# A change to a kernel

A Trainium2 kernel in raw Bass. Each change is traced through the code before it is run; then its result is given, and at the end why.

## The inputs

From the reference program:

~~~python
kernel_name = 'mk_adj_preln_d1_adj_r2_580e47'
_drawn_inputs = setup_inputs
def setup_inputs(seed: int=0):
    np.random.seed(seed)
    _w = jnp.asarray
    def _rec_inputs():
        import jax
        import jax.numpy as jnp
        _gk = jax.random.key(seed)
        x = -9.806e-05 + 1 * jax.random.normal(jax.random.fold_in(_gk, 1), (2048, 128), jnp.float32)
        _a = jax.random.bernoulli(jax.random.fold_in(_gk, 2), 0.0078125, (2048, 2048))
        _a = jnp.logical_or(_a, jnp.eye(2048, dtype=bool))
        _af = _a.astype(jnp.float32)
        _af = _af * jax.random.uniform(jax.random.fold_in(_gk, 3), (2048, 2048), jnp.float32, 0.05, 1)
        adj = _af
        return (x, adj)
    x, adj = _rec_inputs()
    def _L0_gnn_setup():
        import jax, jax.numpy as jnp
        import numpy as np
        N_NODE = 2048
        N_FEA_IN = 128
        N_FEA_OUT = 128
        key = jax.random.key(seed)
        k_x, k_a, k_w, k_att = jax.random.split(key, 4)
        stdv_w = 1.0 / np.sqrt(N_FEA_OUT)
        stdv_a = 1.0 / np.sqrt(2 * N_FEA_OUT)
        X = jax.random.normal(k_x, (N_NODE, N_FEA_IN), dtype=jnp.float32)
        A = jax.random.uniform(k_a, (N_NODE, N_NODE), dtype=jnp.float32)
        W = jax.random.uniform(k_w, (N_FEA_IN, N_FEA_OUT), minval=-stdv_w, maxval=stdv_w, dtype=jnp.float32)
        a = jax.random.uniform(k_att, (1, 2 * N_FEA_OUT), minval=-stdv_a, maxval=stdv_a, dtype=jnp.float32)
        return {'X': X, 'A': A, 'W': W, 'a': a}
    _L0_gnn_all = _L0_gnn_setup()
    _L0_gnn_in = {k: v for k, v in _L0_gnn_all.items() if k in ('W', 'a')}
    del _L0_gnn_all
    return {'x': x, 'adj': adj, 'L0_gnn_W': _L0_gnn_in['W'], 'L0_gnn_a': _L0_gnn_in['a']}
def setup_inputs(seed=0):
    import zlib
    import numpy as np
    out = dict(_drawn_inputs(seed))
    spreads = {}
    factors = {}
    for name, (base, spread) in spreads.items():
        noise = np.random.default_rng([zlib.crc32(name.encode()), seed]).standard_normal(out[name].shape)
        drawn = base * np.exp(spread * noise) if base else spread * noise
        out[name] = jnp.asarray(drawn.astype(out[name].dtype))
    for name, factor in factors.items():
        out[name] = (out[name] * factor).astype(out[name].dtype)
    return out
~~~

## The kernel

This version passes the check below. Parts that the changes do not touch are left out, as marked.

~~~python
from contextlib import ExitStack
import concourse.bass as bass
from concourse import mybir
ALU = mybir.AluOpType
ACT = mybir.ActivationFunctionType
AX_X = mybir.AxisListType.X
F32 = mybir.dt.float32
BF16 = mybir.dt.bfloat16
U32 = mybir.dt.uint32
I32 = mybir.dt.int32
P = 128
SLOPE = 0.01
STEEP = 1.0 - SLOPE
EPS = 1e-5
CH = 512
TINY = 1e-19
def build_gnn(nc, x, adj, w, a, out):
    N, FI = x.shape
    FO = w.shape[1]
    assert FI == P and FO == P and N % (4 * CH) == 0
    T = N // P
    C = N // CH
    G = CH // P
    FA = FO + 2
    COL_C, COL_S, COL_W, FX = FO, FO + 1, FO + 2, FO + 3
    R = P - 2
    S = (N + R * T) // R
    assert S == 2 * T
    LAG = 2
    WARM_PICK = 24
    XW_B = 3
    XW_BANKS = -(-T // XW_B)
    RANK_FROM = 11
    RING = 4
    H = N // 2
    x_rows = x.rearrange("(t p) f -> p t f", p=P)
    out_rows = out.rearrange("(t p) f -> p t f", p=P)
    a_halves = a.rearrange("o (h f) -> (o h) f", h=2)
    with ExitStack() as ctx:
        def sb(name, shape, dt=F32):
            return ctx.enter_context(nc.sbuf_tensor(name, shape, dt))
        def sem(name):
            return ctx.enter_context(nc.semaphore(name))
        adj_t_dram = nc.dram_tensor("adj_t_dram", (N + 2 * T, N), F32, kind="Internal").ap()
        adj_t_rows = adj_t_dram[0:N, :].rearrange("(t p) i -> p t i", p=P)
        table_dram = nc.dram_tensor("table_dram", (N, FX), F32, kind="Internal").ap()
        ps = ctx.enter_context(nc.psum_tensor("ps", [P, 8, CH], F32))
        big = sb("big", [P, T, N])
        ring = sb("ring", [P, RING, N])
        row_bc = sb("row_bc", [P, N])
        reg_w = sb("reg_w", [P, N])
        reg_sq = sb("reg_sq", [P, N])
        reg_n = sb("reg_n", [P, N])
        table = sb("table", [P, T, FX])
# ... lines 55 to 59 left out
        diag = reg_sq[:, :].rearrange("p (t r) -> p t r", r=P)
# ... lines 61 to 65 left out
        def temp(*shape):
            n = 1
            for d in shape:
                n *= d
            at = used[0]
            used[0] += n
            assert used[0] <= N
            v = reg_n[:, at:at + n]
            if len(shape) == 2:
                v = v.rearrange("p (a b) -> p a b", b=shape[1])
            return v
        ident = sb("ident", [P, P])
        ones = sb("ones", [P, P])
        fold = sb("fold", [P, 2 * T])
        zeros = sb("zeros", [P, CH], BF16)
        ones_short = sb("ones_short", [P, 2], BF16)
        w_aug = sb("w_aug", [P, FA])
        iota_step = sb("iota_step", [P, S])
        iota_tile = sb("iota_tile", [P, T])
        iota_chunk = sb("iota_chunk", [P, T])
        node = sb("node", [P, T])
# ... lines 87 to 94 left out
        shift = sb("shift", [P, 2])
        eps_col = sb("eps_col", [P, 2])
        counts = sb("counts", [P, 2, T])
        rank = sb("rank", [P, T])
        rank_u = sb("rank_u", [P, T], U32)
        slot_idx = sb("slot_idx", [P, S], U32)
        slot_gp = sb("slot_gp", [P, S])
        slot_p = sb("slot_p", [P, S])
        block_of = sb("block_of", [P, S])
        block_int = sb("block_int", [P, S], I32)
        goes_on = sb("goes_on", [P, S])
        den_now = sb("den_now", [P, 2, P])
        xw_now = sb("xw_now", [P, RING, FO])
        before, after, iota_row, w_rep = [xw_now[:, k, :] for k in range(4)]
        bound_in = temp(T)
        member_ext = temp(T, T + 1)
        member = temp(T, T)
        member_flat = member.rearrange("p a b -> p (a b)")
        carry_w = temp(T, 2 * T)
        in_step = reg_sq[:, 0:T * S].rearrange("p (t s) -> p t s", s=S)
        pick_step = reg_sq[:, T * S:4 * T * S].rearrange("p (t n) -> p t n", n=3 * S)
        w_t = den_now[:, 0, :]
        a_in = den_now[0:2, 1, :]
        stats = row_bc[:, 0:6 * T].rearrange("p (t n) -> p t n", n=6)
        mean_var = row_bc[:, 6 * T:8 * T].rearrange("p (t n) -> p t n", n=2)
        std = row_bc[:, 8 * T:9 * T]
        rstd = row_bc[:, 9 * T:10 * T]
        PAD = T // 2
        totals = [ring[:, 3, CH + k * (PAD + T) * T:CH + (k + 1) * (PAD + T) * T].rearrange("p (t b) -> p t b", b=T)
                  for k in range(2)]
        wide = ring[:, 3, N - 2 * CH + 256:N - CH + 256].rearrange("p (s b) -> p s b", b=T)
        tied = den_now[:, 0, :].bitcast(BF16)
        carry_parts = ring[:, 0, :]
# ... lines 128 to 130 left out
        att_sum = ring[:, 2, :].rearrange("p (t f) -> p t f", f=P)
# ... lines 132 to 140 left out
        (ld_x, ld_w, ld_a, ident_zero, consts, tri_ok, w_turned, w_turned_sb, wa_done, wa_sb, std_ok, var_ok, norm_ok,
         h_turned, h_sb, xw_done, xw_sb, c_diag_ok, bc_done, bc_sb_dve, bc_sb_act, zeros_ok,
         compared_ok, later_counted, adj_turned, adj_sb, dve_step,
         smax_ok, exps_ok, w_in_table, rank_ok, table_stored, table_loaded, bound_in_ok, bound_done, prefix_done, weights_ok,
         fold_ok, carry_done, carry_parts_ok, fold_done, carry_sb_ok, carry_stored, pick_ok, pick_done, slots_ok, diag_ok, w_bc_done, w_bc_ok,
         den_ok, num_done, num_added, squared, logged, recip_ok, numer_ok, signed_ok, att_ok,
         xw_now_ok, att_used, x_loaded, sum_t_sb, sum_turned, sum_sb, prod_done, prod_sb, prod_turned,
         res_ok) = [sems[n] for n in names]
        ld_adj = [sem(f"ld_adj{s}") for s in range(RING)]
        adj_t_stored = [sem("adj_t_stored0"), sem("adj_t_stored1")]
        gathered = [sem(f"gathered{s}") for s in range(RING)]
        reloaded = [sem(f"reloaded{t}") for t in range(T)]
        stored = [sem("stored0"), sem("stored1")]
        STEP_T = 2
        PIECES = 2 * T // STEP_T
        block = ctx.enter_context(nc.Block())
        @block.sync
        def _(sp):
            sp.dma_start(x_sb, x_rows).then_inc(ld_x, 16)
            sp.dma_start(w_aug[:, 0:FO], w).then_inc(ld_w, 16)
            sp.dma_start(a_in, a_halves).then_inc(ld_a, 16)
            for r in range(T):
                s = r % RING
                if r >= RING:
                    sp.wait_ge(adj_turned, (r - RING + 1) * C)
                sp.dma_start(ring[:, s, :], adj[r * P:(r + 1) * P, :]).then_inc(ld_adj[s], 16)
            for k in range(PIECES):
                half, t = k // (PIECES // 2), k % (PIECES // 2) * STEP_T
                if t == 0:
                    sp.wait_ge(adj_sb, (half + 1) * T * C // 2)
                if k >= 2:
                    sp.wait_ge(adj_t_stored[k % 2], 16 * (k // 2))
                sp.dma_start(adj_t_rows[:, t:t + STEP_T, half * H:(half + 1) * H],
                             big[:, t:t + STEP_T, half * H:(half + 1) * H]).then_inc(adj_t_stored[k % 2], 16)
            for t in range(T):
                sp.wait_ge(att_used, t * C + C)
                sp.dma_start(big[:, t, :], adj_t_dram[t * P:(t + 1) * P, :]).then_inc(reloaded[t], 16)
            sp.wait_ge(num_done, S * C)
            sp.dma_start(x_again, x_rows).then_inc(x_loaded, 16)
            for c in range(C):
                sp.wait_ge(res_ok, c + 1)
                sp.dma_start(out_rows[:, c * G:(c + 1) * G, :], result[:, c % 2]).then_inc(stored[c % 2], 16)
            for s in range(2):
                sp.wait_ge(stored[s], 16 * C // 2)
        @block.gpsimd
        def _(pool):
            nc.gpsimd.memset(ident[:], 0.0).then_inc(ident_zero, 1)
            nc.gpsimd.memset(ones[:], 1.0).then_inc(ident_zero, 1)
            pool.wait_ge(ident_zero, 2)
            nc.gpsimd.affine_select(out=ident[:], in_=ident[:], compare_op=ALU.not_equal, fill=1.0, base=0,
                                    pattern=[[-1, P]], channel_multiplier=1).then_inc(consts, 1)
            nc.gpsimd.affine_select(out=before, in_=ones[:], compare_op=ALU.is_gt, fill=0.0, base=0,
                                    pattern=[[1, P]], channel_multiplier=-1).then_inc(tri_ok, 1)
            nc.gpsimd.affine_select(out=after, in_=ones[:], compare_op=ALU.is_gt, fill=0.0, base=0,
                                    pattern=[[-1, P]], channel_multiplier=1).then_inc(tri_ok, 1)
            for t, base, step, mult in ((iota_row, 0, 1, 0), (iota_step, 0, 1, 0), (iota_tile, 0, P, 0),
                                        (iota_chunk, R, R, 0), (node, 0, P, 1), (prow, 0, 0, 1)):
                nc.gpsimd.iota(t[:, :], pattern=[[step, t.shape[1]]], base=base, channel_multiplier=mult,
                               allow_small_or_imprecise_dtypes=True).then_inc(tri_ok, 1)
            pool.wait_ge(rank_ok, 1)
            pool.wait_ge(w_in_table, 1)
            pool.wait_ge(xw_sb, XW_BANKS)
            for t in range(T):
                nc.gpsimd.indirect_dma_start(
                    out=table_dram, out_offset=bass.IndirectOffsetOnAxis(ap=rank_u[:, t:t + 1], axis=0),
                    in_=table[:, t, :], in_offset=None).then_inc(table_stored, 16)
            pool.wait_ge(table_stored, 16 * T)
            pool.dma_start(table[:], table_dram.rearrange("(t p) f -> p t f", p=P)).then_inc(table_loaded, 16)
            for k in range(2):
                pool.wait_ge(adj_t_stored[k], 16 * PIECES // 2)
            pool.wait_ge(carry_stored, 16)
            pool.wait_ge(slots_ok, 1)
            def gather(s):
                if s >= RING:
                    pool.wait_ge(num_done, (s - RING) * C + C)
                nc.gpsimd.indirect_dma_start(
                    out=ring[:, s % RING, :], out_offset=None, in_=adj_t_dram,
                    in_offset=bass.IndirectOffsetOnAxis(ap=slot_idx[:, s:s + 1], axis=0)).then_inc(
                        gathered[s % RING], 16)
            def numerator(J):
                pool.wait_ge(num_added, (J + T) * C + C)
                for h in range(2):
                    pool.wait_ge(numer_ok, 2 * J + h + 1)
                    nc.gpsimd.tensor_tensor(att_num[:, h * H:(h + 1) * H], att_num[:, h * H:(h + 1) * H],
                                            big[:, J, h * H:(h + 1) * H],
                                            ALU.mult).then_inc(signed_ok, 1)
            def xw_copy(J):
                if J >= RING:
                    pool.wait_ge(att_used, (J - RING) * C + C)
                nc.gpsimd.tensor_copy(xw_now[:, J % RING, :], table[:, J, 0:FO]).then_inc(xw_now_ok, 1)
            for s in range(RING):
                gather(s)
            pool.wait_ge(table_loaded, 16)
            for J in range(RING):
                xw_copy(J)
            for s in range(RING, T + RING):
                gather(s)
            for J in range(T):
                if J >= RING:
                    xw_copy(J)
                numerator(J)
                if J + T + RING < S:
                    gather(J + T + RING)
        @block.tensor
        def _(pe):
            def turn_group(r, g):
                if g == 0:
                    pe.wait_ge(ld_adj[r % RING], (r // RING + 1) * 16)
                if r:
                    pe.wait_ge(adj_sb, (r - 1) * C + g + 1)
                for k in range(G):
                    t = g * G + k
                    last = nc.tensor.transpose(ps[:, C + g, k * P:(k + 1) * P],
                                               ring[:, r % RING, t * P:(t + 1) * P], ident[:])
                last.then_inc(adj_turned, 1)
            def turn_adj(r):
                for g in range(C):
                    turn_group(r, g)
            def keep_warm(bank, n):
                for _ in range(n):
                    nc.tensor.matmul(ps[:, bank, :], zeros[:, 0:P], zeros[:], start=True, stop=True)
# ... lines 262 to 266 left out
            nc.tensor.transpose(ps[:, 0, 0:P], w_aug[:, 0:FO], ident[:])
            nc.tensor.transpose(ps[:, 1, 0:2], a_in, ident[0:2, 0:2]).then_inc(w_turned, 1)
            keep_warm(3, 7)
            turn_adj(0)
            pe.wait_ge(w_turned_sb, 2)
            nc.tensor.matmul(ps[:, 3, 0:2], w_t, a_t[:], start=True, stop=True).then_inc(wa_done, 1)
            for g in range(C):
                if g == 3:
                    pe.wait_ge(wa_sb, 1)
                for k in range(G):
                    t = g * G + k
                    pe.wait_ge(norm_ok, t + 1)
                    last = nc.tensor.transpose(ps[:, g, k * P:(k + 1) * P], x_sb[:, t, :], ident[:])
                last.then_inc(h_turned, 1)
                turn_group(1, g)
            turn_adj(2)
            pe.wait_ge(wa_sb, 1)
            pe.wait_ge(h_sb, C)
            for t in range(T):
# ... lines 286 to 290 left out
                if t % XW_B == XW_B - 1 or t == T - 1:
                    last.then_inc(xw_done, 1)
            turn_adj(3)
            def row_scores(c):
                pe.wait_ge(xw_sb, c + 3)
                nc.tensor.matmul(ps[:, (c + 2) % C, :], w_rep, h_t[:, c * CH:(c + 1) * CH], start=True,
                                 stop=True).then_inc(bc_done, 1)
            def col_scores(c):
                pe.wait_ge(c_diag_ok, c + 1)
                pe.wait_ge(bc_sb_act, c + 1)
                nc.tensor.matmul(ps[:, (c + 2) % C, :], ones[:], c_diag[:, c * G:(c + 1) * G, :], start=True,
                                 stop=True).then_inc(bc_done, 1)
            pe.wait_ge(wa_sb, 2)
            row_scores(0)
# ... lines 305 to 314 left out
            def count_later(t):
                pe.wait_ge(compared_ok, t + 1)
                for b in range(t + 1, T):
                    last = nc.tensor.matmul(ps[:, 0, b:b + 1], compared[t % 4][:, b * P:(b + 1) * P],
                                            ones_short[:, 0:1], start=False, stop=False, skip_group_check=True)
                last.then_inc(later_counted, 1)
            pe.wait_ge(bc_sb_dve, C)
            nc.tensor.matmul(ps[:, 0, 0:T], zeros[:, 0:P], zeros[:, 0:T], start=True, stop=False,
# ... lines 323 to 330 left out
            pe.wait_ge(bound_in_ok, 1)
            nc.tensor.matmul(ps[:, 1, 0:T], ones[:], bound_in, start=True, stop=True).then_inc(bound_done, 1)
            pe.wait_ge(weights_ok, 1)
            nc.tensor.matmul(ps[:, 2, 0:T * T], before, member_flat, start=True, stop=True)
            nc.tensor.matmul(ps[:, 3, 0:T * T], ones[:], member_flat, start=True, stop=True).then_inc(prefix_done, 1)
            def carries(c):
                for t in range(T):
                    q = t % 4 * 2 * T
                    last = nc.tensor.matmul(ps[q:q + 2 * T, C + c, :], carry_w[:, t, :],
                                            big[:, t, c * CH:(c + 1) * CH],
                                            start=(t < 4), stop=(t >= T - 4))
                last.then_inc(carry_done, 1)
            pe.wait_ge(adj_sb, T * C)
            pe.wait_ge(weights_ok, 3)
            for c in range(C):
                carries(c)
            pe.wait_ge(fold_ok, 1)
            for c in range(C):
                pe.wait_ge(carry_parts_ok, c + 1)
                nc.tensor.matmul(ps[0:2 * T, C + c, :], fold[:], carry_parts[:, c * CH:(c + 1) * CH], start=True,
                                 stop=True).then_inc(fold_done, 1)
            pe.wait_ge(pick_ok, 3)
            for t in range(T):
                last = nc.tensor.matmul(ps[:, 3, 0:3 * S], pick_row[:, t, :], pick_step[:, t, :],
                                        start=(t == 0), stop=(t == T - 1))
            last.then_inc(pick_done, 1)
            keep_warm(0, WARM_PICK)
            pe.wait_ge(slots_ok, 1)
            pe.wait_ge(diag_ok, 1)
            for c in range(C):
                nc.tensor.matmul(ps[:, c, :], ones[:], diag[:, c * G:(c + 1) * G, :], start=True,
                                 stop=True).then_inc(w_bc_done, 1)
            pe.wait_ge(carry_sb_ok, C)
            for c in range(C):
                last = nc.tensor.matmul(ps[:, C + c, :], zeros[:, 0:P], zeros[:], start=True, stop=False,
                                        skip_group_check=True)
            last.then_inc(w_bc_done, 1)
            pe.wait_ge(w_bc_ok, C)
            def slots(s, k, c, first=False):
                if c == 0:
                    pe.wait_ge(den_ok, s + 1)
                    pe.wait_ge(gathered[k], (s - k) * (16 // RING) + 16)
                if not first:
                    pe.wait_ge(num_added, s * C + c - C + 1)
                nc.tensor.matmul(ps[:, c, :], den_now[:, k % 2, :], ring[:, k, c * CH:(c + 1) * CH],
                                 start=True, stop=True).then_inc(num_done, 1)
            def product(J, s, c):
                if c == 0:
                    pe.wait_ge(xw_now_ok, J + 1)
                    pe.wait_ge(att_ok, 2 * J + 1)
                if c == C // 2:
                    pe.wait_ge(att_ok, 2 * J + 2)
                nc.tensor.matmul(ps[:, C + c, :], xw_now[:, s, :],
                                 big[:, J, c * CH:(c + 1) * CH],
                                 start=False, stop=False, skip_group_check=True).then_inc(att_used, 1)
            for s in range(RING):
                for c in range(C):
                    slots(s, s, c, s == 0)
            with pe.Fori(1, T // RING) as q:
                for k in range(RING):
                    for c in range(C):
                        slots(q * RING + k, k, c)
            for s in range(T, T + LAG):
                for c in range(C):
                    slots(s, s % RING, c)
            with pe.Fori(0, (T - RING) // RING) as q:
                for k in range(RING):
# ... lines 398 to 407 left out
            for g in range(C):
                pe.wait_ge(sum_t_sb, g + 1)
                for k in range(G):
                    t = g * G + k
                    last = nc.tensor.transpose(ps[:, g, k * P:(k + 1) * P], sum_t[:, t * P:(t + 1) * P], ident[:])
                last.then_inc(sum_turned, 1)
            for t in range(T):
                pe.wait_ge(sum_sb, t // G + 1)
                pe.wait_ge(reloaded[t], 16)
                for c in range(C):
                    last = nc.tensor.matmul(ps[:, C + c, :], att_sum[:, t, :], big[:, t, c * CH:(c + 1) * CH],
                                            start=(t == 0), stop=(t == T - 1))
                    if t == T - 1:
                        last.then_inc(prod_done, 1)
            for c in range(C):
                pe.wait_ge(prod_sb, c + 1)
                if c >= 2:
                    pe.wait_ge(res_ok, c - 1)
                for k in range(G):
                    last = nc.tensor.transpose(ps[:, c % 2, k * P:(k + 1) * P], prod_t[:, c % 2, k * P:(k + 1) * P],
                                               ident[:])
                last.then_inc(prod_turned, 1)
        @block.scalar
        def _(act):
            nc.scalar.preload_act_table_set("sqrt_and_others")
            def copy_turned(r):
                for g in range(C):
                    act.wait_ge(adj_turned, r * C + g + 1)
                    nc.scalar.copy(big[:, g * G:(g + 1) * G, r * P:(r + 1) * P],
                                   ps[:, C + g, :].rearrange("p (k i) -> p k i", k=G)).then_inc(adj_sb, 1)
            act.wait_ge(var_ok, T + 1)
# ... lines 439 to 441 left out
            def copy_scores(c):
                act.wait_ge(bc_done, c + 1)
                nc.scalar.copy(row_bc[:, c * CH:(c + 1) * CH], ps[:, (c + 2) % C, :]).then_inc(bc_sb_act, 1)
            copy_scores(0)
            copy_scores(1)
# ... lines 447 to 459 left out
            for c in range(C):
                act.wait_ge(carry_done, c + 1)
                nc.scalar.copy(carry_parts[:, c * CH:(c + 1) * CH], ps[:, C + c, :]).then_inc(carry_parts_ok, 1)
            for c in range(C):
                act.wait_ge(fold_done, c + 1)
                nc.scalar.copy(carry_sb[:, c * CH:(c + 1) * CH], ps[0:2 * T, C + c, :]).then_inc(carry_sb_ok, 1)
            act.wait_ge(carry_sb_ok, C)
            act.dma_start(adj_t_dram[N:N + 2 * T, :], carry_sb).then_inc(carry_stored, 16)
            for c in range(C):
                act.wait_ge(w_bc_done, c + 1)
                nc.scalar.copy(w_bc[:, c * CH:(c + 1) * CH], ps[:, c, :]).then_inc(w_bc_ok, 1)
            def inverse(J, first=False):
                act.wait_ge(num_added, (J + T) * C + C)
                for h in range(2):
                    n = 2 * J + h
# ... lines 475 to 489 left out
            for c in range(C):
                act.wait_ge(prod_done, c + 1)
                if c >= 2:
                    act.wait_ge(prod_turned, c - 1)
                nc.scalar.copy(prod_t[:, c % 2, :], ps[:, C + c, :]).then_inc(prod_sb, 1)
        @block.vector
        def _(dve):
            chain = [0]
            def link(ins):
                chain[0] += 1
                ins.then_inc(dve_step, 1)
                dve.wait_ge(dve_step, chain[0])
            def loose(ins):
                chain[0] += 1
                ins.then_inc(dve_step, 1)
            V = nc.vector
            V.memset(zeros[:], 0.0).then_inc(zeros_ok, 1)
            V.memset(ones_short[:], 1.0).then_inc(zeros_ok, 1)
            V.memset(eps_col[:, 0:1], EPS).then_inc(var_ok, 1)
# ... lines 509 to 520 left out
            for t in range(T):
                V.tensor_scalar(x_sb[:, t, :], x_sb[:, t, :], mean_var[:, t, 0:1], rstd[:, t:t + 1],
                                ALU.subtract, ALU.mult).then_inc(norm_ok, 1)
                if t == T // 2:
                    dve.wait_ge(wa_done, 1)
                    V.tensor_copy(w_aug[:, FO:FA], ps[:, 3, 0:2]).then_inc(wa_sb, 1)
            dve.wait_ge(wa_sb, 1)
            dve.wait_ge(ident_zero, 2)
            V.tensor_scalar(w_rep, ones[:], w_aug[:, FO + 1:FA], None, ALU.mult).then_inc(wa_sb, 1)
            for g in range(C):
                dve.wait_ge(h_turned, g + 1)
                V.tensor_scalar(h_t[:, g * CH:(g + 1) * CH], ps[:, g, :], 0.0, None, ALU.max).then_inc(h_sb, 1)
            for b in range(XW_BANKS):
                dve.wait_ge(xw_done, b + 1)
# ... lines 535 to 539 left out
            for c in range(C):
                V.tensor_tensor(c_diag[:, c * G:(c + 1) * G, :], ident[:].unsqueeze(1).broadcast_to((P, G, P)),
                                table[:, c * G:(c + 1) * G, COL_C:COL_C + 1].broadcast_to((P, G, P)),
                                ALU.mult).then_inc(c_diag_ok, 1)
            for c in range(C):
                dve.wait_ge(bc_done, C + c + 1)
                V.tensor_copy(col_bc[:, c * CH:(c + 1) * CH], ps[:, (c + 2) % C, :]).then_inc(bc_sb_dve, 1)
            dve.wait_ge(bc_sb_act, C)
            link(V.tensor_reduce(smax[:], row_bc[:], AX_X, ALU.max))
            V.tensor_scalar(shift[:, 0:1], smax[:], STEEP, None, ALU.mult).then_inc(smax_ok, 1)
            V.tensor_scalar(shift[:, 1:2], smax[:], -STEEP, None, ALU.mult).then_inc(smax_ok, 1)
            V.tensor_copy(s_nat[:], table[:, :, COL_S]).then_inc(smax_ok, 1)
            V.tensor_copy(c_nat[:], table[:, :, COL_C]).then_inc(smax_ok, 1)
            link(V.memset(counts[:], 0.0))
            dve.wait_ge(smax_ok, 4)
# ... lines 555 to 579 left out
            def by_tile(v, n):
                return v.unsqueeze(2).broadcast_to((P, v.shape[1], n))
            def by_block(v, n):
                return v.unsqueeze(1).broadcast_to((P, n, v.shape[1]))
# ... lines 584 to 595 left out
            dve.wait_ge(weights_ok, 1)
            V.tensor_reduce(fold[:], ident[:].rearrange("p (q m) -> p m q", q=4), AX_X, ALU.add).then_inc(fold_ok, 1)
            dve.wait_ge(exps_ok, 3)
            link(V.tensor_tensor(gp_nat[:], gp_nat[:], p_nat[:], ALU.mult))
            link(V.tensor_scalar(carry_w[:, :, 0:T], member_ext[:, :, 0:T], -1.0, 1.0, ALU.mult, ALU.add))
            V.tensor_tensor(carry_w[:, :, 0:T], carry_w[:, :, 0:T], by_tile(gp_nat[:], T), ALU.mult).then_inc(weights_ok, 1)
            V.tensor_tensor(carry_w[:, :, T:2 * T], member_ext[:, :, 1:T + 1], by_tile(p_nat[:], T),
                            ALU.mult).then_inc(weights_ok, 1)
            total = totals
            dve.wait_ge(prefix_done, 1)
# ... lines 606 to 646 left out
            for f, v in enumerate((node[:], gp_nat[:], p_nat[:])):
                V.tensor_tensor(pick_step[:, :, f * S:(f + 1) * S], in_step, by_tile(v, S), ALU.mult).then_inc(pick_ok, 1)
            link(V.tensor_tensor(wide[:, :, 0:T - 1], by_block(last_step[:, 0:T - 1], S), by_tile(iota_step[:], T - 1),
                                 ALU.is_le))
# ... lines 651 to 655 left out
            loose(V.tensor_scalar(row_flag[:, 0:1], prow[:], float(R), None, ALU.is_equal))
            link(V.tensor_scalar(row_flag[:, 1:2], prow[:], float(R + 1), None, ALU.is_equal))
            link(V.tensor_tensor(row_flag[:, 2:3], row_flag[:, 0:1], row_flag[:, 1:2], ALU.add))
            link(V.tensor_scalar(row_flag[:, 3:4], row_flag[:, 1:2], float(T), float(N), ALU.mult, ALU.add))
            link(V.tensor_scalar(block_of[:], block_of[:], row_flag[:, 3:4], row_flag[:, 2:3], ALU.add, ALU.mult))
            dve.wait_ge(pick_done, 1)
            link(V.tensor_tensor(block_of[:], block_of[:], ps[:, 3, 0:S], ALU.add))
            loose(V.tensor_copy(slot_idx[:], block_of[:]))
            loose(V.scalar_tensor_tensor(out=slot_gp[:], in0=begins[:], scalar=row_flag[:, 0:1], in1=ps[:, 3, S:2 * S],
                                         op0=ALU.mult, op1=ALU.add))
            link(V.scalar_tensor_tensor(out=slot_p[:], in0=begins[:], scalar=row_flag[:, 1:2],
                                        in1=ps[:, 3, 2 * S:3 * S], op0=ALU.mult, op1=ALU.add))
            V.tensor_scalar(goes_on[:], begins[:], -1.0, 1.0, ALU.mult, ALU.add).then_inc(slots_ok, 1)
            dve.wait_ge(slots_ok, 1)
            dve.wait_ge(table_loaded, 16)
            V.tensor_tensor(diag, ident[:].unsqueeze(1).broadcast_to((P, T, P)),
                            table[:, :, COL_W:FX].broadcast_to((P, T, P)), ALU.mult).then_inc(diag_ok, 1)
            dve.wait_ge(w_bc_ok, C)
            def den(s, k, first=False):
                if not first:
                    dve.wait_ge(num_done, (s - 1) * C)
                J = block_reg(s)
                V.tensor_scalar(den_now[:, k, :], w_bc[:, bass.ds(J * P, P)], slot_gp[:, bass.ds(s, 1)],
                                slot_p[:, bass.ds(s, 1)], ALU.mult, ALU.max).then_inc(den_ok, 1)
            def block_reg(s):
                return V.value_load(block_int[0:1, bass.ds(s, 1)], min_val=0, max_val=T - 1)
            def add(s, c, J):
                dve.wait_ge(num_done, s * C + c + 1)
                part = big[:, J, c * CH:(c + 1) * CH]
                V.scalar_tensor_tensor(out=part, in0=part, scalar=goes_on[:, bass.ds(s, 1)], in1=ps[:, c, :],
                                       op0=ALU.mult, op1=ALU.add).then_inc(num_added, 1)
            def numer(J, h):
                V.tensor_scalar(att_num[:, h * H:(h + 1) * H], row_bc[:, h * H:(h + 1) * H],
                                table[:, J, COL_W:FX], 1.0,
                                ALU.mult, ALU.max).then_inc(numer_ok, 1)
            def att(J, h):
                dve.wait_ge(signed_ok, 2 * J + h + 1)
                dve.wait_ge(recip_ok, 2 * J + h + 1)
                half = big[:, J, h * H:(h + 1) * H]
                V.tensor_tensor(half, att_num[:, h * H:(h + 1) * H], square[:, h * H:(h + 1) * H],
                                ALU.mult).then_inc(att_ok, 1)
            def early_step(s, k, last_adds=True):
                J = block_reg(s)
                for c in range(C):
                    add(s, c, J)
                den(s + 2, k % 2)
            def late_step(s, k, first=False, last=False):
                J = block_reg(s)
                add(s, 0, J)
                add(s, 1, J)
                if not first:
                    att(s - T - 1, 0)
                add(s, 2, J)
                if not first:
                    dve.wait_ge(att_ok, 2 * (s - T - 1) + 1)
                numer(s - T, 0)
                add(s, 3, J)
                if not first:
                    att(s - T - 1, 1)
                    dve.wait_ge(att_ok, 2 * (s - T - 1) + 2)
                numer(s - T, 1)
                if not last:
                    den(s + 2, k % 2)
            den(0, 0, True)
            den(1, 1, True)
            with dve.Fori(0, T // RING) as q:
                for k in range(RING):
                    early_step(q * RING + k, k)
            late_step(T, 0, first=True)
            late_step(T + 1, 1)
            with dve.Fori(0, (T - RING) // RING) as q:
                for k in range(RING):
                    late_step(T + LAG + q * RING + k, (LAG + k) % RING)
            late_step(S - 2, 0, last=True)
            late_step(S - 1, 1, last=True)
            att(T - 1, 0)
            att(T - 1, 1)
            for c in range(C):
                dve.wait_ge(att_used, (T - 1) * C + c + 1)
                V.tensor_copy(sum_t[:, c * CH:(c + 1) * CH], ps[:, C + c, :]).then_inc(sum_t_sb, 1)
            for g in range(C):
                dve.wait_ge(sum_turned, g + 1)
                V.tensor_tensor(att_sum[:, g * G:(g + 1) * G, :], ps[:, g, :].rearrange("p (k f) -> p k f", k=G),
                                by_tile(p_nat[:, g * G:(g + 1) * G], P), ALU.mult).then_inc(sum_sb, 1)
            dve.wait_ge(x_loaded, 16)
            for c in range(C):
# ... lines 742 to 746 left out
_INS = ["x", "adj", "L0_gnn_W", "L0_gnn_a"]
def kernel(**inputs):
# ... lines 749 to 754 left out
    for name in _INS:
        v = _np.ascontiguousarray(inputs[name])
        arrays[f"in_{name}"] = v
        args.append(nc.dram_tensor(f"in_{name}", v.shape, _mybir.dt.from_np(v.dtype), kind="ExternalInput").ap())
    out = nc.dram_tensor("out", inputs["x"].shape, _mybir.dt.float32, kind="ExternalOutput").ap()
# ... lines 760 to 763 left out
~~~

## The check

Each version is built for the chip and then run in the instruction-level simulator with its race detector on. The run must end, and the outputs must be finite and agree with the reference within bounds. A version can fail by a data race, a semaphore race, a deadlock, NaN or inf, wrong values, a read of memory that it has not written, or a refusal by the build. The simulator fills memory that was never written with NaN and refuses most reads of bytes that still belong to an earlier tile.

## Change 1, to the kernel above

~~~diff
--- before.py
+++ after.py
@@ -27,7 +27,6 @@
     S = (N + R * T) // R
     assert S == 2 * T
     LAG = 2
-    WARM_PICK = 24
     XW_B = 3
     XW_BANKS = -(-T // XW_B)
     RANK_FROM = 11
@@ -43,6 +42,7 @@
             return ctx.enter_context(nc.semaphore(name))
         adj_t_dram = nc.dram_tensor("adj_t_dram", (N + 2 * T, N), F32, kind="Internal").ap()
         adj_t_rows = adj_t_dram[0:N, :].rearrange("(t p) i -> p t i", p=P)
+        adj_t_halves = adj_t_dram.rearrange("k (h i) -> (k h) i", h=2)
         table_dram = nc.dram_tensor("table_dram", (N, FX), F32, kind="Internal").ap()
         ps = ctx.enter_context(nc.psum_tensor("ps", [P, 8, CH], F32))
         big = sb("big", [P, T, N])
@@ -77,7 +77,6 @@
         ident = sb("ident", [P, P])
         ones = sb("ones", [P, P])
         fold = sb("fold", [P, 2 * T])
-        zeros = sb("zeros", [P, CH], BF16)
         ones_short = sb("ones_short", [P, 2], BF16)
         w_aug = sb("w_aug", [P, FA])
         iota_step = sb("iota_step", [P, S])
@@ -98,12 +97,13 @@
         rank = sb("rank", [P, T])
         rank_u = sb("rank_u", [P, T], U32)
         slot_idx = sb("slot_idx", [P, S], U32)
+        half_idx = sb("half_idx", [P, 2, RING], U32)
         slot_gp = sb("slot_gp", [P, S])
         slot_p = sb("slot_p", [P, S])
         block_of = sb("block_of", [P, S])
         block_int = sb("block_int", [P, S], I32)
         goes_on = sb("goes_on", [P, S])
-        den_now = sb("den_now", [P, 2, P])
+        den_now = sb("den_now", [P, RING, P])
         xw_now = sb("xw_now", [P, RING, FO])
         before, after, iota_row, w_rep = [xw_now[:, k, :] for k in range(4)]
         bound_in = temp(T)
@@ -115,6 +115,7 @@
         pick_step = reg_sq[:, T * S:4 * T * S].rearrange("p (t n) -> p t n", n=3 * S)
         w_t = den_now[:, 0, :]
         a_in = den_now[0:2, 1, :]
+        zeros = den_now[:, 2:4, :].rearrange("p k n -> p (k n)").bitcast(BF16)
         stats = row_bc[:, 0:6 * T].rearrange("p (t n) -> p t n", n=6)
         mean_var = row_bc[:, 6 * T:8 * T].rearrange("p (t n) -> p t n", n=2)
         std = row_bc[:, 8 * T:9 * T]
@@ -149,10 +150,14 @@
         ld_adj = [sem(f"ld_adj{s}") for s in range(RING)]
         adj_t_stored = [sem("adj_t_stored0"), sem("adj_t_stored1")]
         gathered = [sem(f"gathered{s}") for s in range(RING)]
+        gathered_half = [sem(f"gathered_half{s}") for s in range(RING)]
         reloaded = [sem(f"reloaded{t}") for t in range(T)]
         stored = [sem("stored0"), sem("stored1")]
         STEP_T = 2
         PIECES = 2 * T // STEP_T
+        def early(n):
+            h, s = n // (RING * C // 2), n // (C // 2) % RING
+            return h, s, h * (C // 2) + n % (C // 2)
         block = ctx.enter_context(nc.Block())
         @block.sync
         def _(sp):
@@ -206,17 +211,17 @@
                     in_=table[:, t, :], in_offset=None).then_inc(table_stored, 16)
             pool.wait_ge(table_stored, 16 * T)
             pool.dma_start(table[:], table_dram.rearrange("(t p) f -> p t f", p=P)).then_inc(table_loaded, 16)
-            for k in range(2):
-                pool.wait_ge(adj_t_stored[k], 16 * PIECES // 2)
-            pool.wait_ge(carry_stored, 16)
-            pool.wait_ge(slots_ok, 1)
             def gather(s):
-                if s >= RING:
-                    pool.wait_ge(num_done, (s - RING) * C + C)
+                pool.wait_ge(num_done, (s - RING + 1) * C if s >= 2 * RING else (s + 1) * C // 2)
                 nc.gpsimd.indirect_dma_start(
                     out=ring[:, s % RING, :], out_offset=None, in_=adj_t_dram,
                     in_offset=bass.IndirectOffsetOnAxis(ap=slot_idx[:, s:s + 1], axis=0)).then_inc(
                         gathered[s % RING], 16)
+            def gather_half(s, h):
+                nc.gpsimd.indirect_dma_start(
+                    out=ring[:, s, h * H:(h + 1) * H], out_offset=None, in_=adj_t_halves,
+                    in_offset=bass.IndirectOffsetOnAxis(ap=half_idx[:, h, s:s + 1], axis=0)).then_inc(
+                        gathered[s] if h else gathered_half[s], 16)
             def numerator(J):
                 pool.wait_ge(num_added, (J + T) * C + C)
                 for h in range(2):
@@ -228,8 +233,13 @@
                 if J >= RING:
                     pool.wait_ge(att_used, (J - RING) * C + C)
                 nc.gpsimd.tensor_copy(xw_now[:, J % RING, :], table[:, J, 0:FO]).then_inc(xw_now_ok, 1)
-            for s in range(RING):
-                gather(s)
+            pool.wait_ge(slots_ok, 1)
+            pool.wait_ge(carry_stored, 16)
+            for h in range(2):
+                for k in range(2):
+                    pool.wait_ge(adj_t_stored[k], 16 * (h + 1) * PIECES // 4)
+                for s in range(RING):
+                    gather_half(s, h)
             pool.wait_ge(table_loaded, 16)
             for J in range(RING):
                 xw_copy(J)
@@ -342,22 +352,22 @@
                 last.then_inc(carry_done, 1)
             pe.wait_ge(adj_sb, T * C)
             pe.wait_ge(weights_ok, 3)
-            for c in range(C):
+            for c in range(C - 1):
                 carries(c)
-            pe.wait_ge(fold_ok, 1)
-            for c in range(C):
-                pe.wait_ge(carry_parts_ok, c + 1)
-                nc.tensor.matmul(ps[0:2 * T, C + c, :], fold[:], carry_parts[:, c * CH:(c + 1) * CH], start=True,
-                                 stop=True).then_inc(fold_done, 1)
             pe.wait_ge(pick_ok, 3)
             for t in range(T):
                 last = nc.tensor.matmul(ps[:, 3, 0:3 * S], pick_row[:, t, :], pick_step[:, t, :],
                                         start=(t == 0), stop=(t == T - 1))
             last.then_inc(pick_done, 1)
-            keep_warm(0, WARM_PICK)
+            carries(C - 1)
+            pe.wait_ge(fold_ok, 1)
+            for c in range(C):
+                pe.wait_ge(carry_parts_ok, c + 1)
+                nc.tensor.matmul(ps[0:2 * T, C + c, :], fold[:], carry_parts[:, c * CH:(c + 1) * CH], start=True,
+                                 stop=True).then_inc(fold_done, 1)
             pe.wait_ge(slots_ok, 1)
-            pe.wait_ge(diag_ok, 1)
-            for c in range(C):
+            for c in range(C):
+                pe.wait_ge(diag_ok, c + 1)
                 nc.tensor.matmul(ps[:, c, :], ones[:], diag[:, c * G:(c + 1) * G, :], start=True,
                                  stop=True).then_inc(w_bc_done, 1)
             pe.wait_ge(carry_sb_ok, C)
@@ -366,13 +376,21 @@
                                         skip_group_check=True)
             last.then_inc(w_bc_done, 1)
             pe.wait_ge(w_bc_ok, C)
-            def slots(s, k, c, first=False):
+            def slots(s, k, c):
                 if c == 0:
                     pe.wait_ge(den_ok, s + 1)
                     pe.wait_ge(gathered[k], (s - k) * (16 // RING) + 16)
-                if not first:
-                    pe.wait_ge(num_added, s * C + c - C + 1)
-                nc.tensor.matmul(ps[:, c, :], den_now[:, k % 2, :], ring[:, k, c * CH:(c + 1) * CH],
+                pe.wait_ge(num_added, s * C + c - C + 1)
+                nc.tensor.matmul(ps[:, c, :], den_now[:, k, :], ring[:, k, c * CH:(c + 1) * CH],
+                                 start=True, stop=True).then_inc(num_done, 1)
+            def early_slots(n):
+                h, s, c = early(n)
+                if c % 2 == 0:
+                    pe.wait_ge(den_ok, s + 1)
+                    pe.wait_ge(gathered[s] if h else gathered_half[s], 16)
+                if n >= C:
+                    pe.wait_ge(num_added, n - C + 1)
+                nc.tensor.matmul(ps[:, n % C, :], den_now[:, s, :], ring[:, s, c * CH:(c + 1) * CH],
                                  start=True, stop=True).then_inc(num_done, 1)
             def product(J, s, c):
                 if c == 0:
@@ -383,9 +401,8 @@
                 nc.tensor.matmul(ps[:, C + c, :], xw_now[:, s, :],
                                  big[:, J, c * CH:(c + 1) * CH],
                                  start=False, stop=False, skip_group_check=True).then_inc(att_used, 1)
-            for s in range(RING):
-                for c in range(C):
-                    slots(s, s, c, s == 0)
+            for n in range(RING * C):
+                early_slots(n)
             with pe.Fori(1, T // RING) as q:
                 for k in range(RING):
                     for c in range(C):
@@ -411,15 +428,7 @@
                     t = g * G + k
                     last = nc.tensor.transpose(ps[:, g, k * P:(k + 1) * P], sum_t[:, t * P:(t + 1) * P], ident[:])
                 last.then_inc(sum_turned, 1)
-            for t in range(T):
-                pe.wait_ge(sum_sb, t // G + 1)
-                pe.wait_ge(reloaded[t], 16)
-                for c in range(C):
-                    last = nc.tensor.matmul(ps[:, C + c, :], att_sum[:, t, :], big[:, t, c * CH:(c + 1) * CH],
-                                            start=(t == 0), stop=(t == T - 1))
-                    if t == T - 1:
-                        last.then_inc(prod_done, 1)
-            for c in range(C):
+            def turn_product(c):
                 pe.wait_ge(prod_sb, c + 1)
                 if c >= 2:
                     pe.wait_ge(res_ok, c - 1)
@@ -427,6 +436,17 @@
                     last = nc.tensor.transpose(ps[:, c % 2, k * P:(k + 1) * P], prod_t[:, c % 2, k * P:(k + 1) * P],
                                                ident[:])
                 last.then_inc(prod_turned, 1)
+            for c in range(C):
+                for t in range(T):
+                    if c == 0:
+                        pe.wait_ge(sum_sb, t // G + 1)
+                        pe.wait_ge(reloaded[t], 16)
+                    last = nc.tensor.matmul(ps[:, C + c, :], att_sum[:, t, :], big[:, t, c * CH:(c + 1) * CH],
+                                            start=(t == 0), stop=(t == T - 1))
+                last.then_inc(prod_done, 1)
+                if c:
+                    turn_product(c - 1)
+            turn_product(C - 1)
         @block.scalar
         def _(act):
             nc.scalar.preload_act_table_set("sqrt_and_others")
@@ -661,6 +681,8 @@
             dve.wait_ge(pick_done, 1)
             link(V.tensor_tensor(block_of[:], block_of[:], ps[:, 3, 0:S], ALU.add))
             loose(V.tensor_copy(slot_idx[:], block_of[:]))
+            for h in range(2):
+                loose(V.tensor_scalar(half_idx[:, h, :], block_of[:, 0:RING], 2.0, float(h), ALU.mult, ALU.add))
             loose(V.scalar_tensor_tensor(out=slot_gp[:], in0=begins[:], scalar=row_flag[:, 0:1], in1=ps[:, 3, S:2 * S],
                                          op0=ALU.mult, op1=ALU.add))
             link(V.scalar_tensor_tensor(out=slot_p[:], in0=begins[:], scalar=row_flag[:, 1:2],
@@ -668,12 +690,14 @@
             V.tensor_scalar(goes_on[:], begins[:], -1.0, 1.0, ALU.mult, ALU.add).then_inc(slots_ok, 1)
             dve.wait_ge(slots_ok, 1)
             dve.wait_ge(table_loaded, 16)
-            V.tensor_tensor(diag, ident[:].unsqueeze(1).broadcast_to((P, T, P)),
-                            table[:, :, COL_W:FX].broadcast_to((P, T, P)), ALU.mult).then_inc(diag_ok, 1)
+            for c in range(C):
+                V.tensor_tensor(diag[:, c * G:(c + 1) * G, :], ident[:].unsqueeze(1).broadcast_to((P, G, P)),
+                                table[:, c * G:(c + 1) * G, COL_W:FX].broadcast_to((P, G, P)),
+                                ALU.mult).then_inc(diag_ok, 1)
             dve.wait_ge(w_bc_ok, C)
             def den(s, k, first=False):
                 if not first:
-                    dve.wait_ge(num_done, (s - 1) * C)
+                    dve.wait_ge(num_done, (s - RING + 1) * C)
                 J = block_reg(s)
                 V.tensor_scalar(den_now[:, k, :], w_bc[:, bass.ds(J * P, P)], slot_gp[:, bass.ds(s, 1)],
                                 slot_p[:, bass.ds(s, 1)], ALU.mult, ALU.max).then_inc(den_ok, 1)
@@ -698,7 +722,7 @@
                 J = block_reg(s)
                 for c in range(C):
                     add(s, c, J)
-                den(s + 2, k % 2)
+                den(s + RING, k)
             def late_step(s, k, first=False, last=False):
                 J = block_reg(s)
                 add(s, 0, J)
@@ -715,19 +739,33 @@
                     dve.wait_ge(att_ok, 2 * (s - T - 1) + 2)
                 numer(s - T, 1)
                 if not last:
-                    den(s + 2, k % 2)
-            den(0, 0, True)
-            den(1, 1, True)
-            with dve.Fori(0, T // RING) as q:
+                    den(s + RING, k)
+            dve.wait_ge(w_bc_done, C + 1)
+            for s in range(RING):
+                den(s, s, True)
+            for n in range(RING * C):
+                h, s, c = early(n)
+                dve.wait_ge(num_done, n + 1)
+                if s:
+                    dve.wait_ge(num_added, n - 1)
+                J = block_reg(s)
+                part = big[:, J, c * CH:(c + 1) * CH]
+                V.scalar_tensor_tensor(out=part, in0=part, scalar=goes_on[:, bass.ds(s, 1)], in1=ps[:, n % C, :],
+                                       op0=ALU.mult, op1=ALU.add).then_inc(num_added, 1)
+            for s in range(RING):
+                den(RING + s, s)
+            with dve.Fori(1, T // RING) as q:
                 for k in range(RING):
                     early_step(q * RING + k, k)
             late_step(T, 0, first=True)
             late_step(T + 1, 1)
-            with dve.Fori(0, (T - RING) // RING) as q:
+            late_step(T + 2, 2)
+            late_step(T + 3, 3)
+            with dve.Fori(1, T // RING - 1) as q:
                 for k in range(RING):
-                    late_step(T + LAG + q * RING + k, (LAG + k) % RING)
-            late_step(S - 2, 0, last=True)
-            late_step(S - 1, 1, last=True)
+                    late_step(T + q * RING + k, k)
+            for k in range(RING):
+                late_step(S - RING + k, k, last=True)
             att(T - 1, 0)
             att(T - 1, 1)
             for c in range(C):
~~~

### Trace

1. Hunks in order. WARM_PICK is dropped. `adj_t_halves` is a (4160, 1024) view of `adj_t_dram`. `zeros` moves from its own tensor into `den_now[:, 2:4, :]`, and `den_now` grows to 4 slots. `half_idx` [P,2,4] U32 is added. Four `gathered_half` semaphores and `early(n)` are added. On Pool: a new `gather` wait, `gather_half`, and moved store waits. On PE: pick moves before `carries(3)`, warm-up is removed, `diag_ok` is per chunk, `early_slots` uses banks n%4, and the final product runs c-outer with interleaved turns. On DVE: `half_idx` writes, four diag chunks, `den` four ahead, a static early loop, and re-split late loops. Constants: T=16, C=4, G=4, S=32, RING=4, H=1024.

2. Space and the `zeros` view. `den_now` grows by 2·128·4 = 1024 bytes per partition, and the old `zeros` freed 512·2 = 1024. `half_idx` adds 32 bytes. Printed tensors come to about 212156 bytes against about 208 KiB, with lines 87 to 94 unseen, so the total cannot be formed. The net growth is 32 bytes. The view has 256 fp32 = 512 bf16 columns, as `zeros[:, 0:P]` and `zeros[:]` need.

3. Is `zeros` overwritten while still needed? Its last readers are the matmuls into banks 4..7 before `last.then_inc(w_bc_done, 1)`. That makes `w_bc_done` 4+1 = 5. DVE has `dve.wait_ge(w_bc_done, C + 1)` before `den(2, 2)` and `den(3, 3)`. The earlier aliases `w_t`, `a_in` and `tied` use slots 0 and 1 only. The removed `keep_warm(0, WARM_PICK)` held no wait. Closed by the `C + 1` wait.

4. `half_idx`: DVE computes 2·block_of + h from the linked `block_of`. The largest value is at most 2·2079+1 = 4159, inside 4160 rows and exact in fp32. The two `loose` writes are counted by `chain`, and the following `link(... slot_p ...)` waits for that count before `goes_on` raises `slots_ok`. Pool waits for `slots_ok` 1 first. Row 2k+h of the view is half h of row k, so the address is right.

5. Does half-0 gathering overtake the stores? SP has 16 pieces; pieces 0..7 cover columns 0..1023. Each parity gets 4 pieces per half, so 64 per semaphore. Pool waits `16 * (h + 1) * PIECES // 4` = 64, then 128. `sp.wait_ge(adj_t_stored[k % 2], 16 * (k // 2))` keeps one piece per semaphore in flight, so 64 is exact: piece 8 is not issued until 64 is reached. `carry_stored` covers rows 2048..2079.

6. While half 0 is gathered, half-1 stores still write DRAM columns 1024..2047. Would indirect reads be taken as the whole tensor? The real bytes are disjoint. The 16 scatters into `table_dram` go out with no wait between them and pass, so judging indirect accesses by actual rows is the consistent reading. It stays a small risk.

7. Do early adds overwrite `big` still being stored? n=0..7 gives c in {0,1}, columns 0..1023, whose stores ended before any half-0 gather. n=8..15 gives c in {2,3}, after `gathered[s]`, hence after 128 on both store semaphores. The original also copied other columns of `big` beside a half store, so the strided split is not new.

8. Early schedule on PE. n=0: s0 c0 bank 0; n=1: s0 c1; n=2: s1 c0; n=8: s0 c2 bank 0; n=15: s3 c3 bank 3. Bank reuse: n=4 waits `num_added` 1, n=15 waits 12, so the add of n-4 has read the bank. n<4 follows `w_bc_ok` 4, when ACT has read banks 0..3. Operand waits fall on even c: `den_ok` s+1 and the half's semaphore at 16.

9. Accumulation into the same J. The previous slot at the same c is n-2; `num_added >= n-1` means add n-2 has completed. For s=0 there is no predecessor. At the hand-over, `slots(4,0,c)` waits `num_added` 13+c: 13, 14 cover slot 3's c0 and c1 (n=6, 7), 15 covers n=14, 16 covers n=15. The later `add(4,c)` follows that matmul's `num_done`, so its read is ordered too.

10. Ring reuse by `gather`. s=4 needs n=9 finished: `(4+1)*4//2` = 10. s=5: 12, s=6: 14, s=7: 16. s=8: (8-4+1)·4 = 20, the end of slot 4. s=19: 64. `gathered[0]` counts 16 from half 1, then 32 from gather(4), matching `(4-0)*4+16`. gather(4) cannot be in flight with half 1, because `num_done` 10 needs that half consumed. First-time ring contents: carry_parts ends before `carry_stored`, and `totals`/`wide` end before `slots_ok`.

11. `den`. The four initial calls give `den_ok` 4. `den(4+s, s)` waits only 4(s+1), while slot 0 is read at n=8, 9; suspicion of an early overwrite. The loop above it already passed `num_done` 16 on the same queue, so that wait is subsumed. `early_step(4)` gives den(8) after num_done 20. Early steps end at den(19), late_step 16..19 give 20..23, Fori(1,3) covers s=20..27 and gives 24..31, and the last four steps give none. Total 32, and slot index s%4 matches PE's k.

12. Late deadlock check. PE still runs slots 16, 17 before products; DVE's `att(0)` sits in step 17, whose adds need slot 17. Gather(20) needs `num_done` 68, slot 16. No cycle in the printed lines; PE lines 398-407 are left out.

13. Pick before `carries(3)`: a cycle would need DVE to wait on carry results before `pick_ok`. The printed consumer of `carry_done` is ACT; lines 606-646 are unseen. Bank 3 differs from banks 4..7. Diag rewrites bank 3 only after `slots_ok`, when DVE has read the pick. `diag_ok` c+1 pairs with four chunks, and `pick_done` protects reg_sq. ACT may now write `w_bc` while later diag chunks form. `w_bc` lives with `square`, `att_num` and `row_bc` in the late loop, so reg_w is its natural place, not `diag`.

14. Final product. Bank C+c is complete at t=15, then `prod_done` c+1. turn(0) needs `prod_sb` 1; copy 2 needs `prod_turned` 1; turn(2) needs `prod_sb` 3 and `res_ok` 1; turn(3) needs `prod_turned` 2 via ACT. No cycle. Banks 0 and 1 are free after all `sum_sb` waits at c=0. `result` is now written while `att_sum` and `big` are still read; its place is left out, and the shown plan (`att_sum` in ring slot 2) makes overlap unlikely.

15. `value_load` calls rise from 24 to about 52 in the DVE program. The Trainium skill does not say how many registers that takes, so no finding rests on it.

16. Weighing: no printed line yields a fault. The riskiest new access is half-0 accumulation into `big` and half-0 gathers beside half-1 stores, closed by `pool.wait_ge(adj_t_stored[k], 16 * (h + 1) * PIECES // 4)` with disjoint columns. The forecast is a pass; the remaining doubt is hidden aliasing or a conservative race check.

Verdict before the run: it passes the check (chance of passing: 80 in 100).

### Result

The version passed the check.

## Why change 1 passed

A near version failed with a data race:

~~~text
RaceCondition: Single-core race (core 0)
READ(big) without proper synchronization with prior op WRITE(big) which is DVE instruction #188, but this READ is only synchronized with DVE instructions through #185.
Prior Instruction I-2448 : DVE TensorScalarPtr out=[dt.float32@big_set:R[DVE_tmp_2446][[32768, 128], [1, 512]]] in=[dt.float32@big_set:R[DVE_tmp_2446][[32768, 128], [1, 512]], dt.float32@goes_on_set:[[32, 128], [1, 1]], dt.float32@ps_set:[[4096, 128], [1, 512]]] op0=AluOpType.mult reverse0=False op1=AluOpType.add reverse1=False apply_transpose=False is_tensor_scalar_addr=False is_scalar_tensor_tensor=True is_tensor_tensor_scan=False negate_second_output=False  update:S[num_added]++1
[cut]
~~~

From that version to this one:

~~~diff
--- before.py
+++ after.py
@@ -747,4 +747,6 @@
                 h, s, c = early(n)
                 dve.wait_ge(num_done, n + 1)
+                if s:
+                    dve.wait_ge(num_added, n - 1)
                 J = block_reg(s)
                 part = big[:, J, c * CH:(c + 1) * CH]
~~~

The early loop puts adds to the same columns closer together. By `early(n)`, slot s at column c is step n, and slot s-1 at that column is n-2. When both slots have the same J, add n reads the part of `big` that add n-2 writes.

In the earlier kernel the distance was four. `slots` waited for `num_added` at `s * C + c - C + 1` and `add` waited on `num_done`, so the path through TensorE ordered an add after the one before it on its columns. In `early_slots` the same wait, `n - C + 1`, proves only add n-4.

The added `if s: dve.wait_ge(num_added, n - 1)` proves adds 0 to n-2. At s = 0 the loop has no predecessor at that column.

Without these two lines the near version failed: a DVE add's write to `big`, with `goes_on` and `update:S[num_added]++1`, was unordered with a READ of `big`, synchronized through #185 but not #188. The reading instruction is cut; add n reading after add n-2 is the likely pair.

The rule is in the Trainium skill, and the message fits it: program order on VectorE does not make a read-after-write safe. The skill also measured that one intervening DVE op removes stale reads, and add n-1 intervenes here, so chip harm from the near version is unclear and not run.

The trace in hindsight. Step 9 decided it: predecessor n-2, and `num_added >= n-1` means it has completed. Its hand-over counts 13 to 16 recount correctly. 

Step 16 named another access as riskiest, the half-0 work beside half-1 stores; the near version broke at step 9's place.

The pass settles, for this check, step 6's doubt about indirect reads beside stores, step 15's about registers and step 2's about space. Steps 12, 13 and 14 rested partly on left-out lines: the product loop, the place of `w_bc` and the place of `result`.

To carry over. When a reordered VectorE accumulation brings updates of the same bytes closer together, recount what the wait through the other engine still proves; if the distance is now shorter than that wait covers, a wait (here one on the engine's own completion count) or an explicit drain must cover the last writer.
